# A change to a kernel

A Trainium2 kernel in raw Bass. Each change is traced through the code before it is run; then its result is given, and at the end why.

## The inputs

The reference program's inputs, by name, type and shape:

~~~text
x: float32 [512, 768]
src: int32 [8704]
dst: int32 [8704]
edge_type_3: int32 [8704]
edge_type_4: int32 [8704]
L0_gnn_W1: float32 [768, 6144]
L0_gnn_a_src1: float32 [8, 768]
L0_gnn_a_dst1: float32 [8, 768]
L0_gnn_b1: float32 [6144]
L0_gnn_W2: float32 [6144, 768]
L0_gnn_a_src2: float32 [1, 768]
L0_gnn_a_dst2: float32 [1, 768]
L0_gnn_b2: float32 [768]
L1_gnn_W1: float32 [3, 768, 768]
L1_gnn_q1: float32 [768, 4]
L1_gnn_k1: float32 [768, 4]
L1_gnn_b1: float32 [768]
L1_gnn_W2: float32 [3, 768, 768]
L1_gnn_q2: float32 [768, 1]
L1_gnn_k2: float32 [768, 1]
L1_gnn_b2: float32 [768]
L2_gnn_W1: float32 [4, 768, 768]
L2_gnn_root1: float32 [768, 768]
L2_gnn_b1: float32 [768]
L2_gnn_W2: float32 [4, 768, 768]
L2_gnn_root2: float32 [768, 768]
L2_gnn_b2: float32 [768]
L2_gnn_W3: float32 [4, 768, 768]
L2_gnn_root3: float32 [768, 768]
L2_gnn_b3: float32 [768]
L3_gnn_W1: float32 [768, 768]
L3_gnn_b1: float32 [768]
L3_gnn_W2: float32 [768, 768]
L3_gnn_b2: float32 [768]
~~~

## The kernel

This version passes the check below. Parts that the changes do not touch are left out, as marked.

~~~python
from contextlib import ExitStack
import concourse.bass as bass
import numpy as np
from concourse import mybir
F32 = mybir.dt.float32
F32R = mybir.dt.float32r
BF16 = mybir.dt.bfloat16
F16 = mybir.dt.float16
I16 = mybir.dt.int16
I32 = mybir.dt.int32
ALU = mybir.AluOpType
ACT = mybir.ActivationFunctionType
P = 128
N = 512
D = 768
E = 8704
NB = N // P
KB = D // P
HW = D // 2
HEADS0 = 8
HEADS1 = 4
REL3 = 3
REL4 = 4
CH = E // P
# ... lines 25 to 27 left out
SLOPE = 0.2
# ... lines 29 to 44 left out
    ident = ctx.enter_context(nc.sbuf_tensor("ident", [P, P], F32))
# ... lines 46 to 51 left out
WT_PIECES = 2 * 3
WT_GROUPS = 3 * WT_PIECES // 2
# ... lines 54 to 56 left out
BUCKETS = 8
CHUNKS = CH + BUCKETS - 1
CW = CHUNKS + 1
# ... lines 60 to 71 left out
def count_and_weigh(nc, shared, x, weights, attn1, bias_rows, counts, masks, flag):
    edges, wkq, hidden_bias = shared["edges"], shared["wkq"], shared["hidden_bias"]
    with ExitStack() as ctx:
        def sb(name, shape, dt):
            return ctx.enter_context(nc.sbuf_tensor(name, shape, dt))
        def sem(name):
            return ctx.enter_context(nc.semaphore(name))
# ... lines 79 to 84 left out
        with nc.sbuf_tensor("chunk_hot", [P, CH, CW], F16) as chunk_hot:
# ... lines 86 to 111 left out
        with nc.sbuf_tensor("slot_hot", [P, CH, P], F16) as slot_hot:
# ... lines 113 to 115 left out
        total = sb("total", [P, NB, N], I16)
        part_count = sb("part_count", [P, NB, N], I16)
        with nc.sbuf_tensor("fields_hot", [P, CH, 2, CW], F16) as fields_hot:
# ... lines 119 to 133 left out
        with nc.sbuf_tensor("past", [1, BUCKETS - 1, CW], F32) as past:
# ... lines 135 to 144 left out
        ps = ctx.enter_context(nc.psum_tensor("count_ps", [P, 8, N], F32))
# ... lines 146 to 249 left out
            def copy(dst, src):
                return nc.scalar.activation(dst, src, ACT.Copy)
            def copy_weights(g):
                act.wait_ge(wt_turned, g + 1)
                copy(wt_cols[:, g % 2], ps[:, 4 + g % 2]).then_inc(wt_copied, 1)
# ... lines 255 to 280 left out
        def _(dve):
# ... lines 282 to 323 left out
            for k in range(BUCKETS):
                ins = nc.vector.scalar_tensor_tensor(place_parts[:, k], prefix[:, k // 4, k % 4], bases[:, 3, 3 + k:4 + k],
# ... lines 326 to 342 left out
            for i in range(ROUTE_PIECES):
# ... lines 344 to 347 left out
                for a, field in enumerate((dst_field, src_field)):
                    ins = nc.vector.tensor_tensor(fields_hot[:, part, a].rearrange("p c (s w) -> p c s w", w=2), chunks,
# ... lines 350 to 524 left out
RING = 5
GCN_BANK = (0, 1, 4, 5, 6, 7)
HEAD_STEPS = 20
TURN_BLOCK = 32
W_AT = 84
PIECES = [(0, slice(0, P)), (1, slice(0, 64)), (1, slice(64, P)), (2, slice(0, P)),
# ... lines 531 to 538 stand in the diff
    return max(i for i in range(t) if late_bank(i) == late_bank(t))
def relational_items():
    items = []
    for h in range(HEADS1):
        for s in range(REL3 * NB):
            items.append((h, s, None))
# ... lines 545 to 547 left out
def graph_layers(nc, shared, x, weights, attn0, attn1, attn2, bias_cols, bias_rows, counts, masks, flag, kept, out):
# ... lines 549 to 551 left out
    with ExitStack() as ctx:
        def sb(name, shape, dt):
            return ctx.enter_context(nc.sbuf_tensor(name, shape, dt))
        def sem(name):
            return ctx.enter_context(nc.semaphore(name))
        with nc.sbuf_tensor("last_raw", [P, WT_PIECES, 2, HW], F32) as last_raw:
            pass
        cols_x = sb("cols_x", [P, 2, KB, N], F32R)
        with nc.sbuf_tensor("second_resid", [P, 2, KB * N], F32) as second_resid:
            pass
        wide = [sb("wide0", [P, 2, KB * N], F32R)]
        with nc.sbuf_tensor("first_resid", [P, 2, KB * N], F32) as first_resid:
            pass
        wide += [sb("wide1", [P, 2, KB * N], F32R)]
        with nc.sbuf_tensor("mask_rows", [P, REL3, NB, N], BF16) as mask_rows:
            pass
        wide += [sb("wide2", [P, 2, KB * N], F32R)]
        with nc.sbuf_tensor("fourth_parts", [P, 4, NB, N], I16) as fourth_parts:
            pass
        prob = sb("prob", [P, 2, NB, N], F32R)
        has_first, has_second, tally, ident_b, most, count_ps = shared["carried"]
# ... lines 573 to 578 left out
        multi = sb("multi", [P, NB * D], F32)
        mask = sb("edge_mask", [P, NB, N], BF16)
# ... lines 581 to 586 stand in the diff
        ident = shared["ident"]
        ones = sb("ones", [P, P], F32R)
        sel = sb("sel", [P, 3 * 8], F32R)
# ... lines 590 to 593 left out
        al1 = sb("al1", [P, 2, REL3, HEADS1, NB], F32)
        kc = sb("kc", [P, HEADS1, NB, 2], F32)
        ks = sb("ks", [P, 2, 2, NB], F32)
        ks1 = sb("ks1", [P, 2, REL3, HEADS1, NB], F32)
        mx = sb("mx", [P, NB], F32)
        mx1 = sb("mx1", [P, REL3, HEADS1, NB], F32)
        uv = sb("uv", [P, 2, NB], F32)
        uv1 = sb("uv1", [P, 2, REL3, HEADS1, NB], F32)
        uvc = sb("uvc", [P, REL3 * HEADS1 * NB * 4], F32)
        uv_parts = uvc[:].rearrange("p (m a h r w) -> p r w a h m", m=NB, a=2, h=HEADS1, r=REL3)
        uvc_of = [uvc[:, 64 * r:64 * r + 4 * NB].rearrange("p (m i) -> p m i", i=4) for r in range(REL3)]
        zc = sb("zc", [P, 2, NB], F32)
# ... lines 606 to 619 left out
        vec = multi[:, 1024:1024 + 2 * D].rearrange("p (a f) -> p a f", a=2)
        vec4 = multi[:].rearrange("p (a f) -> p a f", a=NB)
        resid = multi[:].rearrange("p (m f) -> p m f", m=NB)
        scale_bc = multi[:, 1024:].rearrange("p (r n) -> p r n", r=REL4)
        y_tiles = [yt[:, 0], yt[:, 1], multi[:, 2560:2560 + N]]
# ... lines 625 to 630 stand in the diff
        y_ring = [yt[:, 0], yt[:, 1], hv.rearrange("p a n -> p (a n)")[:, 0:N]]
        cnt16 = mask[:].bitcast(I16)
        kq_cols = shared["kq_cols"]
        wt_raw = acc_flat.rearrange("p (i a f) -> p i a f", i=4, a=2)
        wt_cols = [r_den[:], multi[:, 2560:2560 + N]]
        wk_row = wide[2][0:8, :, 0:D]
# ... lines 637 to 644 left out
        ps = ctx.enter_context(nc.psum_tensor("ps", [P, 8, N], F32))
# ... lines 646 to 655 left out
        tile_copied = sem("tile_copied")
# ... lines 657 to 661 left out
        misc_done = sem("misc_done")
        kc_ready = sem("kc_ready")
        uv_ready = sem("uv_ready")
        q_ready = sem("q_ready")
# ... lines 666 to 671 left out
        max_done = sem("max_done")
# ... lines 673 to 684 left out
        alpha_hi = sem("alpha_hi")
        alpha_lo = sem("alpha_lo")
# ... lines 687 to 692 stand in the diff
        wt_copied = sem("late_copied")
        wk_done = sem("late_done")
# ... lines 695 to 727 left out
        step = sem("step")
        vec_in = sem("vec_in")
        cnt_in = sem("cnt_in")
        mask_in = sem("mask_in")
# ... lines 732 to 797 left out
        def _(pool):
# ... lines 799 to 819 left out
            def relation_low(first_tile, first_pass, ahead=None, before={}):
                for r in range(REL3):
                    for u in range(8):
                        n, m = u // 4, u % 4
                        part = slice(n * HW, (n + 1) * HW)
                        if 8 * r + u in before:
                            item_lows(*before[8 * r + u])
                        if ahead is not None and (r, u) == (REL3 - 1, 7):
                            ahead()
                        pool.wait_ge(tile_copied, first_tile + 8 * r + u + 1)
                        low_of(rows[r][:, 1, m, part], hv[:, m % 2], rows[r][:, 0, m, part]).then_inc(rows_low, 1)
                        if m == 3 and first_pass + 2 * r + n not in (38, 39, 44, 45):
                            weights_low(n, 3 * (first_pass + 2 * r + n))
# ... lines 833 to 836 left out
            items = relational_items()
            def item_lows(first, end):
                for i in range(first, end):
                    h, s, c = items[i]
                    pool.wait_ge(x_hi, W_AT + i + 1)
                    if i == EARLY_TILES or c is not None or items[i - 1][2] is not None:
                        pool.wait_ge(x_lo, W_AT + i)
                    if c is None:
                        low_of(prob[:, 1, s % 4, :], y_ring1[i % 3], prob[:, 0, s % 4, :]).then_inc(x_lo, 1)
                        if (h, s) == (HEADS1 - 1, REL3 * NB - 1):
                            weights_low(1, 3 * 39)
                            pool.wait_ge(w_low, 3 * 40)
                    else:
                        f, part = PIECES[2 * h + c]
                        low_of(cols_x[part, 1, f, :], y_ring1[i % 3][part], cols_x[part, 0, f, :]).then_inc(x_lo, 1)
# ... lines 852 to 859 stand in the diff
                if t == 2 * NB - 1:
                    weights_low(0, 3 * 44)
                    weights_low(1, 3 * 45)
            for i in range(8):
                m, part = i // 2, slice(i % 2 * HW, (i % 2 + 1) * HW)
# ... lines 865 to 870 left out
        def _(pe):
            def product(j, m, left, free, value, turned=None, ready=None, bank=None):
                bank = m if bank is None else bank
                if free is not None:
                    pe.wait_ge(free, value)
                for k in range(KB):
                    if turned is not None and m == 0:
                        pe.wait_ge(turn_lo, turned + k + 1)
                    if ready is not None:
                        pe.wait_ge(ready[0], ready[1] + k + 1)
# ... lines 881 to 887 left out
            def turn_small(table, width):
                for m in range(NB):
                    mm = nc.tensor.transpose(ps[0:width, 6, m * P:(m + 1) * P], table[:, m, :], ident[:])
                mm.then_inc(misc_done, 1)
# ... lines 892 to 897 left out
            def spread_uv():
                nc.tensor.matmul(ps[:, 7, :], pick[:, 0:1].to_broadcast([P, P]), alpha[:], start=True, stop=True)
                nc.tensor.matmul(ps[:, 6, :], pick[:, 1:2].to_broadcast([P, P]), alpha[:], start=True, stop=True).then_inc(misc_done, 1)
# ... lines 901 to 1032 left out
            def eighth_head(h, j):
# ... lines 1034 to 1037 left out
                def spread():
# ... lines 1039 to 1068 left out
            nc.tensor.transpose(ps[0:1, 6, 0:P], most[:], ident[:]).then_inc(most_turned, 1)
# ... lines 1070 to 1079 left out
            def turn_last(g):
                turn_weights(g, WT_GROUPS)
            def weigh_last(g):
                weigh_weights(g, WT_GROUPS)
            pe.wait_ge(last_in, 16 * WT_PIECES)
            turn_last(0)
# ... lines 1086 to 1107 stand in the diff
            weigh_last(8)
            def turn_last_weights():
                pe.wait_ge(wk_hi, 2)
                for k in range(KB):
                    mm = nc.tensor.transpose(ps[:, 4, 8 * k:8 * (k + 1)], hv_rows[0:8, k * P:(k + 1) * P], ident[0:8, 0:8])
                mm.then_inc(wk_turned, 1)
            def row_sums(source, weights_of, x_base, first_sem, first_value, units, small=(), dotted=None, late=None):
                for s in range(NB):
# ... lines 1116 to 1120 left out
                    if s == NB - 1:
                        mm.then_inc(misc_done, 1)
# ... lines 1123 to 1184 left out
            def max_round(kc_count, q_count, part):
# ... lines 1186 to 1188 left out
                else:
                    pe.wait_ge(q_ready, q_count)
# ... lines 1191 to 1199 left out
            def attention_columns():
                for m in range(NB):
                    mm = nc.tensor.matmul(ps[:, 5, 24 * m:24 * (m + 1)], alpha[0:112, m * P:(m + 1) * P], sel[0:112, :],
# ... lines 1203 to 1222 stand in the diff
                    pe.wait_ge(x_pre, tile_at((g - 2) // REL3, (g - 2) % REL3 * NB + NB - 1) + 1)
                spread_one(g, 1).then_inc(v_done, 1)
            def spread_u(g):
                pe.wait_ge(vb_ready, 10 + g)
                spread_one(g, 0).then_inc(u_done, 1)
            def relation_tile(t):
                r, n, m = t // 8, t % 8 // 4, t % 4
                slot_of[0] = n
                bank = late_bank(t)
                if t < NB:
                    product(32, m, cols_x, row_read, 4 + m + 1, turned=KB)
                else:
                    product(32 + 2 * r + n, m, cols_x, tile_copied, 64 + bank_before(t) + 1, bank=bank)
            rounds = REL3 * HEADS1
            def weighted_tile(tile):
                g, s = tile // NB, tile % NB
# ... lines 1239 to 1245 stand in the diff
                        pe.wait_ge(agg_read, 48 + 2 * (h - 1))
# ... lines 1247 to 1255 stand in the diff
                begin, end = r == 0 and s == 0, r == REL3 - 1 and s == NB - 1
                for a in range(2):
                    nc.tensor.matmul(ps[:, 4 + h % 2, :], ones[:], prob[:, a, s, :], start=(begin and a == 0), stop=(end and a == 1))
                for c in range(2):
                    f = chunk0 + c
                    for a, b in ((0, 0), (0, 1), (1, 0)):
                        mm = nc.tensor.matmul(ps[:, 2 * (h % 2) + c, :], rows[r][:, a, s, f * P:(f + 1) * P], prob[:, b, s, :],
                                              start=(begin and a + b == 0), stop=(end and a == 1))
                mm.then_inc(p_used, 1)
            for t in range(REL3 * 8):
# ... lines 1266 to 1268 left out
                elif t == 1:
                    pe.wait_ge(alpha_lo, 1)
# ... lines 1271 to 1292 stand in the diff
                    for k in chunks:
                        if m == 0 and k % 2 == 0:
# ... lines 1295 to 1308 left out
            for r in range(REL3):
                for u in range(8):
# ... lines 1311 to 1318 left out
                    if r == 2 and u == 4:
                        pe.wait_ge(uv_ready, 11)
                        turn_small(uvc_of[0], 4)
                    elif r == 2 and u == 5:
                        pe.wait_ge(q_ready, 33)
# ... lines 1324 to 1363 left out
            def edge_sums(number, cnt, back=None, scaled=cols_done, first_back=0):
                pe.wait_ge(cnt_lo, cnt)
                for f in range(KB):
# ... lines 1367 to 1375 left out
                    bank = ps[:, 4 + f % 2, :]
# ... lines 1377 to 1387 left out
            def source_sums(number, cnt, split, banks):
# ... lines 1389 to 1396 left out
                for f in range(KB):
                    bank = ps[:, banks[f], :]
# ... lines 1399 to 1413 left out
            def layer_product(j, left, added, turned=None, ready=None):
                for u in range(8):
                    n, m = u // 4, u % 4
                    slot_of[0] = n
                    product(j + n, m, left, acc_added, added + 4 * n - 4 + m + 1, turned=turned if u == 0 else None,
                            ready=ready if u == 0 else None)
# ... lines 1420 to 1484 left out
        def _(act):
            def copy(dst, src):
                return nc.scalar.activation(dst, src, ACT.Copy)
# ... lines 1488 to 1495 left out
            def copy_tile(j, m, n, q, dst, first=False, lows=None, dots_done=None, direct=False, bank=None):
                bank = m if bank is None else bank
# ... lines 1498 to 1511 left out
            def copy_v1(g):
                act.wait_ge(v_done, g + 1)
                copy(v_sets1[g % 2], ps[:, 6 + g % 2, :]).then_inc(vb_ready, 1)
# ... lines 1515 to 1540 left out
            def copy_weights(first, end, base=0):
                for g in range(first, end):
                    act.wait_ge(wt_turned, base + g + 1)
                    copy(wt_cols[g % 2], ps[:, 4 + g % 2, :]).then_inc(wt_copied, 1)
            def head(h, parity, j_rows, j_out, with_next, with_last):
# ... lines 1546 to 1583 left out
                else:
# ... lines 1585 to 1587 left out
                    copy(wk_row[:, 0, :], ps[0:8, 0:2, :].rearrange("p b n -> p (b n)")[:, 0:D]).then_inc(wk_hi, 1)
# ... lines 1589 to 1597 left out
            for u in range(8):
# ... lines 1599 to 1601 left out
                elif u in (4, 6):
                    act.wait_ge(mask_turned, u - 3)
                    nc.scalar.activation(first_rows(u - 4), turned_masks(u - 4), ACT.Copy, scale=-NEG, bias=NEG).then_inc(mask_act, 1)
            act.wait_ge(mask_turned, NB + 2)
            nc.scalar.activation(mask_rows[:, 2, 0:2], last_masks(0), ACT.Copy, scale=-NEG, bias=NEG).then_inc(mask_act, 1)
# ... lines 1607 to 1618 left out
            for m in range(NB):
                act.wait_ge(acc_added, 64 + NB + m + 1)
# ... lines 1621 to 1635 stand in the diff
                    act.wait_ge(wk_done, 2)
                    copy(hv_rows[0:8, :], ps[0:8, 0:2, :].rearrange("p b n -> p (b n)")[:, 0:D]).then_inc(wk_hi, 1)
# ... lines 1638 to 1647 left out
            split_high(33, 1)
            for m in range(NB):
# ... lines 1650 to 1658 stand in the diff
                    h, s, c = items[i]
                    if c is None:
                        exponential(W_AT + i, i % 2, ks1[:, 1, s // 4, h, s % 4:s % 4 + 1])
# ... lines 1662 to 1664 left out
            def high_item(i):
                if i >= 1:
                    h, s, c = items[i - 1]
                    if c is None:
                        tile = 12 * h + s
# ... lines 1670 to 1676 stand in the diff
                    else:
                        f, part = PIECES[2 * h + c]
# ... lines 1679 to 1681 left out
            def item_steps(first, end):
                for i in range(first, end):
                    result_tile = i < len(items) - 1 and items[i][2] is not None
                    for stage in (high_item, exp_item) if result_tile else (exp_item, high_item):
                        stage(i)
            for r in range(REL3):
# ... lines 1688 to 1715 stand in the diff
                        exponential(140 + 4 * r + s, s % 2, ks1[:, 1, r, 0, s:s + 1])
                    if s >= 1:
                        high(140 + 4 * r + s - 1, y_ring[(4 * r + s - 1) % 3], prob_sets[r % 2][:, 0, s - 1, :])
            act.wait_ge(x_lo, W_AT + len(items) - 2)
            act.dma_start(acc[:, 0:2], attn2.partition_broadcast(P)).then_inc(vec_in, 16)
            act.dma_start(mask[:], masks[1]).then_inc(mask_in, 16)
            for r in range(REL3):
                for u in range(8):
# ... lines 1724 to 1734 left out
                    if r and u == 7:
                        act.wait_ge(max_done, 21 + r)
                        act.dma_start(mask[:], masks[1 + r]).then_inc(mask_in, 16)
# ... lines 1738 to 1860 left out
        def _(dve):
            base, local = [0], [0]
            def mark(ins):
                local[0] += 1
                ins.then_inc(step, 1)
            def wait_steps():
                dve.wait_ge(step, base[0] + local[0])
# ... lines 1868 to 1873 left out
            def copy(dst, src):
                return nc.vector.tensor_copy(dst, src)
# ... lines 1876 to 1884 left out
            def split_tile(q, m, n, dst, dots, dotted=None, direct=False):
                dve.wait_ge(tile_copied, q + 1)
# ... lines 1887 to 1894 left out
                for v, (vector, total) in enumerate(dots):
                    if v >= 2:
                        wait_all_but_one()
                    if n == 0:
                        ins = dot(yt[:, v % 2, 0:HW], tile, vector[:, part], 0.0, al_part[:, v, m:m + 1])
                    else:
                        ins = dot(yt[:, v % 2, 0:HW], tile, vector[:, part], al_part[:, v, m:m + 1], total[:, m:m + 1])
                    ins.then_inc(rows_ready, 1) if v == len(dots) - 1 else mark(ins)
            def source_columns(term, scaled=None, h=0):
                high, low_part = kc[:, h, :, 0], kc[:, h, :, 1]
                mark(nc.vector.tensor_copy(high.bitcast(F32R), term))
                if scaled is not None:
                    nc.vector.tensor_scalar(scaled[0], term, 1.0 - SLOPE, None, ALU.mult)
# ... lines 1908 to 1920 stand in the diff
            def leaky(z):
                wait_steps()
                mark(nc.vector.scalar_tensor_tensor(z, z, SLOPE, z, ALU.mult, ALU.max))
                wait_steps()
            def without_edges(z):
                mark(nc.vector.scalar_tensor_tensor(z, z, 0.01 * NEG, z, ALU.is_gt, ALU.mult))
# ... lines 1927 to 1936 left out
            def exponent(w, slot, source, u, v, first=False):
                if not first:
                    dve.wait_ge(x_mid, w - 1)
                nc.vector.scalar_tensor_tensor(xt[:, slot], u, source, v, ALU.add, ALU.max).then_inc(x_pre, 1)
            def weigh(w, slot, y, count, before=None):
                dve.wait_ge(x_exp, w + 1)
                if before is not None:
                    dve.wait_ge(x_lo, before)
                nc.vector.scalar_tensor_tensor(y, xt[:, slot], 1.0, count, ALU.min, ALU.mult).then_inc(x_mid, 1)
# ... lines 1946 to 1948 left out
            def elu_start(read, slot, y, bank, bias, before, part=slice(0, P)):
                dve.wait_ge(x_lo, before)
                nc.vector.tensor_tensor(y[part], bank[part], r_den[part], ALU.mult).then_inc(agg_read, 1)
                dve.wait_ge(agg_read, read + 1)
                nc.vector.tensor_scalar(xt[part, slot], y[part], bias, 0.0, ALU.add, ALU.min).then_inc(x_pre, 1)
# ... lines 1954 to 2000 left out
            def prob_slot(h, parity, s, with_last=True):
                if s < NB:
                    exponent(h * 10 + s, s % 2, ks[:, parity, 0, s:s + 1], ps[:, 7, :], v_bc[:], first=not with_last and s < 2)
                if 1 <= s <= NB:
                    if s >= 3 and h < HEADS0:
                        dve.wait_ge(den_sum, 3 * h + (s - 2))
                    weigh(h * 10 + (s - 1), (s - 1) % 2, y_tiles[(s - 1) % 2], count16[0][:, s - 1, :],
                          before=None if not with_last and s <= 2 else h * 10 + (s - 2))
# ... lines 2009 to 2015 left out
            def small_uv(h, parity, first=False):
                target = al[:, parity, 1]
# ... lines 2018 to 2139 left out
            def read_denominators(misc, first):
                dve.wait_ge(misc_done, misc)
                bank = ps[:, 5, 0:2 * NB:2]
# ... lines 2143 to 2146 left out
            def add_bias_to_residual(layer, target=resid, bias=b_row):
                dve.wait_ge(res_in, 16 * (2 + layer))
                dve.wait_ge(b_in, 16 * B_ROW_AT[layer])
                for m in range(NB):
                    ins = add(target[:, m, :], target[:, m, :], bias)
# ... lines 2152 to 2190 left out
            def attention_rows(u):
# ... lines 2192 to 2195 left out
                nc.vector.scalar_tensor_tensor(acc[:, m, part], ps[:, FIRST_BANK[i], 0:HW], zc[:, 1, m:m + 1], resid0[:, m, part],
                                               ALU.mult, ALU.add).then_inc(row_read, 1)
                dve.wait_ge(row_read, i + 1)
            def relation_rows(u):
# ... lines 2200 to 2204 left out
                nc.vector.scalar_tensor_tensor(acc[:, m, part], ps[:, LAST_BANK[i], 0:HW], zc[:, 1, m:m + 1], acc[:, m, part],
                                               ALU.mult, ALU.add).then_inc(row_read, 1)
# ... lines 2207 to 2212 left out
            read_denominators(45, True)
            invert_denominators(1)
# ... lines 2215 to 2222 stand in the diff
                mark(nc.vector.tensor_tensor(mx1[:, 0, span], mx1[:, 0, span], mx1[:, 1, span], ALU.max))
                wait_steps()
                mark(nc.vector.tensor_tensor(mx1[:, 0, span], mx1[:, 0, span], mx1[:, 2, span], ALU.max))
                wait_steps()
                without_edges(mx1[:, 0, span])
# ... lines 2228 to 2256 stand in the diff
                dve.wait_ge(p_used, 12 * (h + 1))
                denominators(ps[:, 4 + h % 2, :])
            def start(i):
                h, s, c = items[i]
                if c is None:
                    g = REL3 * h + s // 4
# ... lines 2263 to 2280 left out
            for i in range(len(items) + 1):
                result_tile = i < len(items) - 1 and items[i][2] is not None
                if i < len(items) and not result_tile:
                    start(i)
                if i >= 1:
                    middle(i - 1)
                if result_tile:
# ... lines 2288 to 2293 stand in the diff
                part = slice(n * HW, (n + 1) * HW)
                dve.wait_ge(tile_copied, 88 + 8 * r + u + 1)
                dve.wait_ge(rows_ready, 64 + 8 * r + u)
                for v in range(2):
                    total = al1[:, v, r, 0, m:m + 1]
                    start = 0.0 if n == 0 else al_part[:, v, m:m + 1]
                    ins = dot(dot_scratch[v], ps[:, m, 0:HW], acc[:, v, part], start, al_part[:, v, m:m + 1] if n == 0 else total)
                    ins.then_inc(rows_ready, 1) if v else mark(ins)
# ... lines 2302 to 2323 left out
            def read_rows(r, units):
                for u in units:
                    n, m = u // 4, u % 4
                    part = slice(n * HW, (n + 1) * HW)
                    bank = ps[:, (8 * r + u) % RING, 0:HW]
                    dve.wait_ge(row_done, 8 + 8 * r + u + 1)
                    if r == 0:
                        copy(acc[:, m, part], bank).then_inc(row_read, 1)
                    else:
                        add(acc[:, m, part], acc[:, m, part], bank).then_inc(row_read, 1)
            dve.wait_ge(vec_in, 160)
# ... lines 2335 to 2341 stand in the diff
                    product_dots(r, u)
                    if r == 2 and u == 7:
                        probabilities(0, 2, 3)
                    if r and u == 4 - r:
                        dve.wait_ge(rows_ready, 64 + 8 * r + u + 1)
                        relation_logits(r - 1, 70 + 2 * (r - 1) + 1, 21 + r, 140)
                        if r == 2:
                            greatest(1)
                            mark(relation_parts(0, mx[:]))
                            relation_parts(1, mx[:]).then_inc(uv_ready, 1)
                dve.wait_ge(rows_ready, 72 + 8 * r)
                scale_sources(r, 1)
            source_columns(al1[:, 0, 2, 0])
            probabilities(0, 3)
# ... lines 2356 to 2362 stand in the diff
            sub(mx1[:, 1, 0], mx1[:, 1, 0], mx[:]).then_inc(fade_in, 1)
            relation_parts(2, mx[:]).then_inc(uv_ready, 1)
# ... lines 2365 to 2377 left out
            nc.vector.tensor_tensor(mx1[:, 1, 0], mx1[:, 1, 0], zc[:, 1], ALU.mult).then_inc(fade_scaled, 1)
# ... lines 2379 to 2385 left out
            def edge_tiles(number, scale, dst, banks=(4, 5) * 3):
                for f in range(KB + 1):
                    t = number * KB + f
                    if f < KB:
# ... lines 2390 to 2392 left out
                        nc.vector.tensor_tensor(xt[:, f % 2], ps[:, banks[f], :], scale, ALU.mult).then_inc(y_done, 1)
                    if f >= 1:
                        dve.wait_ge(y_hi, t)
                        sub(dst[:, 1, f - 1, :], xt[:, (f - 1) % 2], f32(dst[:, 0, f - 1, :])).then_inc(y_lo, 1)
# ... lines 2397 to 2413 left out
            for layer in range(3):
                for r in range(REL4):
# ... lines 2416 to 2430 left out
                    else:
                        dve.wait_ge(cnt_in, 16 * 17)
                        for m in range(NB):
                            ins = add(cnt16[:, m, m * P:(m + 1) * P], cnt16[:, m, m * P:(m + 1) * P], ident[:])
# ... lines 2435 to 2475 left out
def kernel(**inputs):
# ... lines 2477 to 2507 left out
    masks = nc.dram_tensor("masks", [4, P, NB, N], BF16).ap()
# ... lines 2509 to 2517 left out
~~~

## The check

Each version is built for the chip and then run in the instruction-level simulator with its race detector on. The run must end, and the outputs must be finite and agree with the reference within bounds. A version can fail by a data race, a semaphore race, a deadlock, NaN or inf, wrong values, a read of memory that it has not written, or a refusal by the build. The simulator fills memory that was never written with NaN and refuses most reads of bytes that still belong to an earlier tile.

## Change 1, to the kernel above

~~~diff
--- before.py
+++ after.py
@@ -531,8 +531,15 @@
           (3, slice(0, P)), (4, slice(0, 64)), (4, slice(64, P)), (5, slice(0, P))]
 def tile_at(h, s):
     return W_AT + 12 * h + s + 2 * max(h - 1, 0) + (1 if h and s > 6 else 0) + (1 if h and s > 9 else 0)
-LATE = 20
-ITEM_SPAN = [(0, 3), (3, 6), (6, 8), (8, 10), (10, 11)]
+LATE = 8
+FIRST_SUM = 10
+RELATION_ORDER = [(r, 0) for r in range(REL3)] + [(r, h) for h in range(1, HEADS1) for r in range(REL3)]
+SPREAD_BANK = (7, 4, 6, 7, 4, 5, 5, 5, 5, 5, 5, 5)
+SPREAD_AT = {2: 2, 3: 3, 4: 4, 5: 5, 11: 6, 12: 7, 13: 8, 14: 9, 15: 10, 16: 11}
+SUM_AT = {t: t - FIRST_SUM if t < 18 else t - 12 for t in (10, 11, 12, 13, 14, 15, 16, 17, 20, 21, 22, 23)}
+STEPS_AT = {8: (0, 2), 9: (2, 3), 10: (3, 5), 11: (5, 6), 12: (6, 7), 13: (7, 8), 14: (8, 9), 15: (9, 10), 16: (10, 11), 17: (11, 12),
+            21: (12, 13), 22: (13, 14), 23: (14, 15)}
+LOWS_BEFORE = {12: (4, 5), 13: (5, 6), 14: (6, 7), 15: (7, 8), 16: (8, 9), 17: (9, 10), 18: (10, 11), 22: (11, 12), 23: (12, 13)}
 def late_bank(t):
     return 2 + t % 2 if t >= LATE else t % NB
 def bank_before(t):
@@ -581,6 +588,8 @@
         xt = sb("xt", [P, 2, N], F32)
         yt = sb("yt", [P, 2, N], F32)
         v_bc = sb("v_bc", [P, N], F32)
+        with nc.sbuf_tensor("alpha0", [P, N], F32R) as alpha0:
+            pass
         r_den = sb("r_den", [P, N], F32)
         den_cols = sb("den_cols", [P, N // TURN_BLOCK], F32)
         alpha = sb("alpha", [P, N], F32R)
@@ -625,6 +634,9 @@
         acc_flat = acc.rearrange("p m f -> p (m f)")
         cols = acc_flat.rearrange("p (k n) -> p k n", k=KB)
         mask2 = acc_flat[:, 2048:].bitcast(BF16).rearrange("p (m n) -> p m n", m=NB)
+        mask3 = [part.bitcast(BF16).rearrange("p (m n) -> p m n", m=2) for part in (v_bc[:], acc_flat[:, 3 * N:4 * N])]
+        relation_masks = [[mask[:, m, :] for m in range(NB)], [mask2[:, m, :] for m in range(NB)],
+                          [mask3[m // 2][:, m % 2, :] for m in range(NB)]]
         v_sets1 = [acc_flat[:, N * i:N * (i + 1)] for i in range(2)]
         uv_sets2 = [(r_den[:], v_bc[:]), (acc_flat[:, 2 * D:2 * D + N], acc_flat[:, 2 * D + N:2 * D + 2 * N])]
         y_ring1 = [yt[:, 0], yt[:, 1], acc_flat[:, 2 * N:3 * N]]
@@ -687,6 +699,10 @@
         alpha_cols = sem("alpha_cols")
         spread_done = sem("spread_done")
         mask2_in = sem("mask2_in")
+        mask3_in = sem("mask3_in")
+        uv0_ready = sem("uv0_ready")
+        uv0_turned = sem("uv0_turned")
+        uv0_copied = sem("uv0_copied")
         wt_in = [sem(f"late_in{i}") for i in range(4)]
         last_in = sem("last_in")
         wt_turned = sem("late_turned")
@@ -852,8 +868,8 @@
                         if 2 * h + c < 3:
                             pool.wait_ge(x_lo, W_AT + i + 1)
                             part_low(0, 3 * 38, 2 * h + c)
-            relation_low(64, 34, before={21: (4, 5), 22: (5, 7), 23: (7, 9)})
-            item_lows(9, len(items))
+            relation_low(64, 34, before=LOWS_BEFORE)
+            item_lows(LOWS_BEFORE[23][1], len(items))
             relation_low(88, 40, ahead=lambda: probability_low(0))
             for t in range(1, REL3 * NB):
                 probability_low(t)
@@ -1086,22 +1102,22 @@
             turn_last(1)
             pe.wait_ge(acc_added, 70)
             weigh_last(0)
-            turn_last(2)
             pe.wait_ge(kc_ready, 9)
             turn_source()
-            weigh_last(1)
-            turn_last(3)
+            turn_last(2)
             pe.wait_ge(q_ready, 17)
             spread_source()
-            for g in range(2, 5):
+            for g in range(1, 4):
                 weigh_last(g)
                 turn_last(g + 2)
             pe.wait_ge(uv_ready, 9)
             turn_small(uvc_of[0], 4)
+            weigh_last(4)
+            pe.wait_ge(q_ready, 18)
+            spread_uv()
+            turn_last(6)
             weigh_last(5)
             turn_last(7)
-            pe.wait_ge(q_ready, 18)
-            spread_uv()
             weigh_last(6)
             turn_last(8)
             weigh_last(7)
@@ -1203,20 +1219,25 @@
                                           start=True, stop=True)
                 mm.then_inc(alpha_cols, 1)
             def spread_relation(i):
-                r, h = i // HEADS1, i % HEADS1
+                r, h = RELATION_ORDER[i]
                 if i >= 2:
-                    pe.wait_ge(max_done, 9 + i - 1)
+                    pe.wait_ge(max_done, 9 + max([k + 1 for k in range(i) if SPREAD_BANK[k] == SPREAD_BANK[i]] + [2 if i == 5 else 0]))
                 v = 8 * r + h
-                nc.tensor.matmul(ps[:, (7, 4)[i % 2], :], sel[0:112, v:v + 1].to_broadcast([112, P]), alpha[0:112, :],
+                nc.tensor.matmul(ps[:, SPREAD_BANK[i], :], sel[0:112, v:v + 1].to_broadcast([112, P]), alpha[0:112, :],
                                  start=True, stop=True).then_inc(spread_done, 1)
+            def turn_first_uv():
+                pe.wait_ge(uv0_ready, 1)
+                for m in range(NB):
+                    mm = nc.tensor.transpose(ps[0:48, 6, m * P:(m + 1) * P], uvc[:, 48 * m:48 * (m + 1)], ident[:])
+                mm.then_inc(uv0_turned, 1)
             def turn_all_uv():
                 pe.wait_ge(uv_ready, 10)
                 for m in range(NB):
-                    mm = nc.tensor.transpose(ps[0:48, 6, m * P:(m + 1) * P], uvc[:, 48 * m:48 * (m + 1)], ident[:])
+                    mm = nc.tensor.transpose(ps[0:48, 5, m * P:(m + 1) * P], uvc[:, 48 * m:48 * (m + 1)], ident[:])
                 mm.then_inc(misc_done, 24)
             def spread_one(g, w):
                 v = 2 * g + w
-                return nc.tensor.matmul(ps[:, 6 + g % 2, :], sel[:, v:v + 1].to_broadcast([P, P]), alpha[:],
+                return nc.tensor.matmul(ps[:, 6 + g % 2, :], sel[:, v:v + 1].to_broadcast([P, P]), alpha0[:] if g < REL3 else alpha[:],
                                         start=True, stop=True)
             def spread_v(g):
                 if g >= 2:
@@ -1239,7 +1260,8 @@
                 h, r = g // REL3, g % REL3
                 if s == 0:
                     if g == 0:
-                        pe.wait_ge(tile_copied, 64 + 18)
+                        pe.wait_ge(tile_copied, 64 + LATE - 2)
+                        pe.wait_ge(max_done, 14)
                     if r == 0 and h == 1:
                         pe.wait_ge(tile_copied, 88)
                     elif r == 0 and h >= 2:
@@ -1247,9 +1269,9 @@
                         pe.wait_ge(rd_done, 8 + h - 1)
                     if h == 0:
                         pe.wait_ge(rows_low, 8 * r + NB)
-                elif s == 1 and g + 2 < rounds:
+                elif s == 1 and g + 2 < rounds and g != 1:
                     spread_v(g + 2)
-                elif s == 2 and g + 2 < rounds:
+                elif s == 2 and g + 2 < rounds and g != 1:
                     spread_u(g + 2)
                 pe.wait_ge(x_lo, tile_at(h, r * NB + s) + 1)
                 chunk0 = (0, 1, 3, 4)[h]
@@ -1271,22 +1293,29 @@
                     spread_relation(0)
                     attention_columns()
                     spread_relation(1)
-                elif t < rounds:
-                    spread_relation(t)
-                elif t == 16:
+                elif t == 6:
+                    turn_first_uv()
+                elif t == 7:
+                    pe.wait_ge(uv0_copied, 1)
+                    spread_v(0)
+                elif t == 8:
+                    spread_u(0)
+                    pe.wait_ge(max_done, 13)
+                    spread_v(1)
+                elif t == 9:
+                    spread_u(1)
+                elif t == 19:
                     turn_all_uv()
-                elif t == 17:
+                if t in SPREAD_AT:
+                    spread_relation(SPREAD_AT[t])
+                if t in SUM_AT:
+                    weighted_tile(SUM_AT[t])
+                if t == 20:
                     pe.wait_ge(q_ready, 30)
-                    spread_v(0)
-                elif t == 18:
-                    spread_u(0)
-                    spread_v(1)
-                elif t == 19:
-                    spread_u(1)
-                if LATE <= t < 23:
-                    weighted_tile(2 * (t - LATE))
-                    weighted_tile(2 * (t - LATE) + 1)
-            for tile in range(2 * (23 - LATE), NB * rounds):
+                    spread_v(3)
+                elif t == 21:
+                    spread_u(3)
+            for tile in range(NB * REL3, NB * rounds):
                 weighted_tile(tile)
             def first_product(j, tiles, chunks):
                 for m in tiles:
@@ -1621,15 +1650,15 @@
                 copy(rows[0][:, 0, m, :], acc[:, m, :]).then_inc(rows_top, 1)
             copy_weights(0, 2, WT_GROUPS)
             copy_rows(41, 2)
-            copy_weights(2, 7, WT_GROUPS)
+            copy_weights(2, 6, WT_GROUPS)
             copy_rows(43, 4)
-            copy_weights(7, 8, WT_GROUPS)
             copy_v(44)
+            copy_weights(6, 7, WT_GROUPS)
             for s in range(NB + 1):
                 if s < NB:
                     exponential(80 + s, s % 2, ks[:, 0, 1, s:s + 1])
-                if s == 0:
-                    copy_weights(8, 9, WT_GROUPS)
+                if s < 2:
+                    copy_weights(7 + s, 8 + s, WT_GROUPS)
                 if s >= 1:
                     high(80 + s - 1, y_tiles[(s - 1) % 2], prob[:, 0, s - 1, :])
                 if s == 2:
@@ -1650,9 +1679,11 @@
                 block_root(0, m)
             act.dma_start(mask[:], masks[1]).then_inc(mask_in, 16)
             keep(0)
+            act.dma_start(mask3[0], masks[3][:, 0:2]).then_inc(mask3_in, 16)
             turn(KB)
             act.wait_ge(kept_out, 16)
             act.dma_start(acc_flat[:, 2048:].bitcast(BF16).rearrange("p (m n) -> p m n", m=NB), masks[2]).then_inc(mask2_in, 16)
+            act.dma_start(mask3[1], masks[3][:, 2:4]).then_inc(mask3_in, 16)
             items = relational_items()
             def exp_item(i):
                 if i < len(items):
@@ -1670,7 +1701,7 @@
                         if tile >= NB:
                             act.wait_ge(p_used, tile - NB + 1)
                         high(W_AT + i - 1, y_ring1[(i - 1) % 3], prob[:, 0, s % 4, :])
-                        if s % 4 == 3 and tile // 4 + 2 < REL3 * HEADS1:
+                        if s % 4 == 3 and tile // 4 + 2 < REL3 * HEADS1 and tile // 4 not in (0, 1):
                             copy_v1(tile // 4 + 2)
                         if (h, s) == (HEADS1 - 1, REL3 * NB - 1):
                             split_high(39, 1)
@@ -1688,28 +1719,36 @@
                 for u in range(8):
                     n, m = u // 4, u % 4
                     t = 8 * r + u
-                    if t == 7:
-                        act.wait_ge(max_done, 13)
-                        act.dma_start(mask[:], masks[3]).then_inc(mask_in, 16)
+                    if t == 2:
+                        act.wait_ge(max_done, 10)
                         for i in range(REL3):
                             act.dma_start(count16[i], counts[SLOT3 + i]).then_inc(cnt_in, 16)
                     copy_tile(32 + 2 * r + n, m, n, 64 + t, rows[r], lows=t, dots_done=64, bank=late_bank(t))
                     if m == 3 and t < 19:
                         split_high(34 + 2 * r + n, n)
-                    elif t == 12:
-                        nc.scalar.activation(mx[:, 0:1], mx[:, 0:1], ACT.Exp, scale=0.0)
+                    elif t == 5:
+                        nc.scalar.activation(zc[:, 1, 0:1], mx[:, 0:1], ACT.Exp, scale=0.0)
                     if t == 0:
                         act.wait_ge(alpha_done, 1)
                         copy(alpha[0:48, :], ps[0:48, 6, :]).then_inc(alpha_hi, 1)
-                    if t == 16:
+                    elif t == 6:
+                        act.wait_ge(uv0_turned, 1)
+                        copy(alpha0[0:48, :], ps[0:48, 6, :]).then_inc(uv0_copied, 1)
+                    elif t == 7:
+                        copy_v1(0)
+                    elif t == 8:
+                        copy_v1(1)
+                    elif t == 11:
+                        copy_v1(2)
+                    elif t == 19:
                         act.wait_ge(misc_done, 69)
                         nc.scalar.activation(alpha[64:112, :], alpha[64:112, :].bitcast(F32), ACT.Copy, scale=0.0)
-                        copy(alpha[0:48, :], ps[0:48, 6, :]).then_inc(q_ready, 12)
-                    elif t == 17 or t == 18:
-                        copy_v1(t - 17)
-                    elif t >= 19:
-                        item_steps(*ITEM_SPAN[t - 19])
-            item_steps(ITEM_SPAN[-1][1], len(items) + 1)
+                        copy(alpha[0:48, :], ps[0:48, 5, :]).then_inc(q_ready, 12)
+                    elif t == 20:
+                        copy_v1(3)
+                    if t in STEPS_AT:
+                        item_steps(*STEPS_AT[t])
+            item_steps(STEPS_AT[23][1], len(items) + 1)
             def exponentials(r, first=0, end=NB + 1):
                 for s in range(first, end):
                     if s < NB:
@@ -1908,13 +1947,14 @@
                     nc.vector.tensor_scalar(scaled[1], term, SLOPE, None, ALU.mult)
                 wait_steps()
                 sub(low_part, term, high).then_inc(kc_ready, 1)
-            def maxima(misc, total, done, tiles=None, bank=7, spread=misc_done, mask=mask):
+            def maxima(misc, total, done, tiles=None, bank=7, spread=misc_done, mask=relation_masks[0], scratch=None):
                 if tiles is not None:
                     dve.wait_ge(x_lo, tiles)
                 dve.wait_ge(spread, misc)
                 nc.vector.memset(waited[:], 0.0)
                 for m in range(NB):
-                    ins = nc.vector.tensor_tensor_reduce(out=(xt, yt)[m // 2][:, m % 2], in0=ps[:, bank, :], in1=mask[:, m, :], scale=1.0,
+                    ins = nc.vector.tensor_tensor_reduce(out=(xt, yt)[m // 2][:, m % 2] if scratch is None else scratch[m],
+                                                         in0=ps[:, bank, :], in1=mask[m], scale=1.0,
                                                          scalar=-3.0e38, op0=ALU.add, op1=ALU.max, accum_out=total[:, m:m + 1])
                 ins.then_inc(max_done, 1)
                 dve.wait_ge(max_done, done)
@@ -2215,8 +2255,7 @@
             block_norm(0, attention_rows, order=BLOCK_ORDER)
             dve.wait_ge(acc_ready, NB)
             turn(KB)
-            def relation_uv(heads):
-                span = slice(0, heads)
+            def relation_uv(span, ready):
                 z, target = mx1[:, :, span], al1[:, 1, :, span]
                 mark(add(z, z, target))
                 leaky(z)
@@ -2228,29 +2267,39 @@
                 for r in range(REL3):
                     ins = u_and_v(target[:, r], mx1[:, 0, span], uv1[:, 0, r, span], uv1[:, 1, r, span],
                                   [uv_parts[:, r, w, a, span] for w in range(2) for a in range(2)])
-                    ins.then_inc(uv_ready, 1) if r == REL3 - 1 else mark(ins)
+                    ins.then_inc(ready, 1) if r == REL3 - 1 else mark(ins)
             def scale_sources(r, heads):
                 span = slice(0, heads)
                 for i, by in enumerate((1.0 - SLOPE, SLOPE)):
                     nc.vector.tensor_scalar(ks1[:, i, r, span], al1[:, 0, r, span], by, None, ALU.mult)
             dve.wait_ge(alpha_hi, 1)
             sub(alpha[64:112, :], ps[0:48, 6, :], f32(alpha[0:48, :])).then_inc(alpha_lo, 1)
-            for i in range(REL3 * HEADS1):
-                r, h = i // HEADS1, i % HEADS1
-                if r == 1:
+            def relation_maxima(i):
+                r, h = RELATION_ORDER[i]
+                if r == 0:
+                    dve.wait_ge(mask_in, 32)
+                elif r == 1:
                     dve.wait_ge(mask2_in, 16)
                 else:
-                    dve.wait_ge(mask_in, 32 + 8 * r)
-                maxima(i + 1, mx1[:, r, h], 10 + i, 84, bank=(7, 4)[i % 2], spread=spread_done, mask=mask2 if r == 1 else mask)
-                if i == 0:
-                    dve.wait_ge(alpha_cols, 1)
-                    by_side = ps[:, 5, 0:24 * NB].rearrange("p (m r s h) -> p s r h m", m=NB, r=REL3, s=2)
-                    for s in range(2):
-                        mark(copy(al1[:, s], by_side[:, s]))
-                    wait_steps()
-                    for s, by in enumerate((1.0 - SLOPE, SLOPE)):
-                        mark(nc.vector.tensor_scalar(ks1[:, s], al1[:, 0], by, None, ALU.mult))
-            relation_uv(HEADS1)
+                    dve.wait_ge(mask3_in, 32)
+                maxima(i + 1, mx1[:, r, h], 10 + i, 84, bank=SPREAD_BANK[i], spread=spread_done, mask=relation_masks[r],
+                       scratch=[mx[:, m:m + 1].to_broadcast([P, N]) for m in range(NB)] if i > 4 else None)
+            mark(nc.vector.memset(uvc[:], 0.0))
+            mark(nc.vector.memset(alpha0[:].bitcast(F32), 0.0))
+            relation_maxima(0)
+            dve.wait_ge(alpha_cols, 1)
+            by_side = ps[:, 5, 0:24 * NB].rearrange("p (m r s h) -> p s r h m", m=NB, r=REL3, s=2)
+            for s in range(2):
+                mark(copy(al1[:, s], by_side[:, s]))
+            wait_steps()
+            for s, by in enumerate((1.0 - SLOPE, SLOPE)):
+                mark(nc.vector.tensor_scalar(ks1[:, s], al1[:, 0], by, None, ALU.mult))
+            relation_maxima(1)
+            relation_maxima(2)
+            relation_uv(slice(0, 1), uv0_ready)
+            dve.wait_ge(uv0_ready, 1)
+            relation_maxima(3)
+            relation_maxima(4)
             dve.wait_ge(cnt_in, 64)
             items = relational_items()
             def head_denominators(h):
@@ -2288,6 +2337,10 @@
                     start(i)
                 if 2 <= i < EARLY_TILES + 2:
                     low(W_AT + i - 2, y_ring1[(i - 2) % 3], prob[:, 1, i - 2, :], prob[:, 0, i - 2, :])
+                if 3 <= i < 10:
+                    relation_maxima(i + 2)
+                if i == 9:
+                    relation_uv(slice(1, HEADS1), uv_ready)
             dot_scratch = [acc_flat[:, i:i + HW] for i in (2 * D + 2 * N, 2 * D)]
             def product_dots(r, u):
                 n, m = u // 4, u % 4
@@ -2335,7 +2388,7 @@
             for r in range(REL3):
                 for u in range(8):
                     if r and u == 0:
-                        dve.wait_ge(mask_in, 16 * (3 + r))
+                        dve.wait_ge(mask_in, 16 * (2 + r))
                         source_columns(al1[:, 0, r - 1, 0])
                     if r == 2 and u == 6:
                         probabilities(0, 0, 2)
@@ -2356,7 +2409,7 @@
             probabilities(1)
             read_denominators(79, True)
             read_rows(0, range(NB))
-            dve.wait_ge(mask_in, 16 * 6)
+            dve.wait_ge(mask_in, 16 * 5)
             relation_logits(2, 80, 24, 148)
             read_rows(0, range(NB, 8))
             greatest(2)
~~~

### Trace

1. Hunks in order.
   - Constants: `LATE = 8`, plus the tables for spreads, sums, steps and lows.
   - `alpha0` allocated and released just before `r_den`, so it can share those bytes.
   - `mask3` in `v_bc` and `acc_flat[1536:2048]`; `relation_masks`.
   - Four new semaphores.
   - Pool order (`LOWS_BEFORE`).
   - PE order of the last weight groups.
   - `spread_relation` banks 7,4,6,7,4,5...; `turn_first_uv` in bank 6; `turn_all_uv` in bank 5; `spread_one` reads `alpha0` for g<3.
   - `weighted_tile` waits and the PE loop.
   - ACT weight copies, `mask3` DMAs, `copy_v1` places, `count16` loads, table warm-up, steps.
   - DVE `maxima` scratch, `relation_uv` split in two, maxima inside the item loop.
   - `mask_in` values.

2. Weight groups. PE order is now turn 0, 1, weigh 0, source turn, turn 2, source spread, then (weigh 1, turn 3), (2, 4), (3, 5), uv turn, weigh 4, uv spread, turn 6, weigh 5, turn 7, weigh 6, turn 8, weigh 7, weigh 8. Each turn g still follows weigh g-2, so `wt_cols[g % 2]` is free. ACT copies 0-1, rows 41, copies 2-5, rows 43, v 44, copy 6, then 7 and 8 at s=0 and 1. Copy 5 needs turn 5, which needs weigh 3 and so copy 3. Copy 6 needs turn 6, after `spread_uv`, whose q_ready 18 comes from `copy_rows(43, 4)`. No cycle, and the misc_done order (source turn, source spread, uv turn, uv spread) is unchanged.

3. Product banks. With `LATE = 8`, tiles 0-7 use t%4, later ones 2 + t%2. Tile 8 waits on tile 6, tile 9 on 7, tile 10 on 8, through `bank_before`. Sums for h=0 write banks 0, 1 and 4. The last tiles in banks 0 and 1 are 4 and 5; `pe.wait_ge(tile_copied, 64 + LATE - 2)` is 70, met after tile 5. Bank 4 is last read by maxima 4, whose done value is 14, and that is waited for. Closed.

4. Spread banks. i=2 waits only for 9. Is bank 6 free? It held the alpha rows, read by ACT (`alpha_hi`) and DVE (`alpha_lo`), and PE waits `alpha_lo` 1 at t=1. i=3 waits 10, i=4 waits 11. i=5 waits 11, which DVE posts after the bank 5 `by_side` copies and their `wait_steps()`. i=6 waits 15, i=11 waits 20; each is the previous bank 5 reader. `turn_first_uv` follows `uv0_ready`, after maxima 2 has read bank 6. `spread_v(1)` in bank 7 waits 13, maxima 3. Closed.

5. `alpha0` under `r_den`. DVE memsets all 128 partitions, marked, and `relation_uv` drains the steps in `leaky` before `uv0_ready`. ACT fills rows 0-47 after `uv0_turned`; rows 48-127 are zero. Column `2 * g + w` matches the (h r w) order in `uvc`, whose unwritten columns are zeroed first. The last read is `spread_u(2)`, inside weighted tile 2. Does DVE write `r_den` earlier? `head_denominators` waits `p_used` 12 for h=0, after that. The old `wt_cols[0]` reader, weigh 8, lies in the previous layer's chain, before the block norm. Closed.

6. Masks. `v_bc` holds 2048 bytes, exactly two bf16 rows of 512; `acc_flat` 1536-2047 likewise. It lies between `y_ring1[2]` (1024-1535) and `mask2` (2048 on). The second half is loaded after `kept_out`, like `mask2`. DVE waits `mask3_in` 32, the full count of both DMAs. The `mask_in` total loses one load: values 48, 64, 80 match `16 * (2 + r)` and `16 * 5`. The default `mask=relation_masks[0]` suits `in1=mask[m]`.

7. Item loop start. PE t=7 does `spread_v(0)`, ACT t=7 copies it, PE t=8 does `spread_u(0)`, then waits 13. DVE reaches maxima 3 and 4 with only spreads at t=3 and t=4. ACT steps 0-1 at t=8, 2 at t=9, 3-4 at t=10. DVE i=2 lows item 0, so weighted tile 0 at PE t=10 is met. DVE i=3 runs maxima 5, spread at t=5. Item 4 needs u_done 2, from PE t=9.

8. Middle trips. DVE i=4 ends in maxima 6, waiting for the spread at PE t=11. PE t=11 needs tile 9 copied, which needs nothing later. That spread stands before weighted tile 1, which contains `spread_v(2)`; ACT t=11 copies it and then runs step 5, whose start follows maxima 6. DVE i=5 needs spread 7 at PE t=12, after tile 10 is copied; weighted tile 2 then needs vb_ready 12 from ACT t=11. Pool, before tile 12's low, waits for high 4, issued at ACT t=11. The pattern shifts by one to i=9, where maxima 11 needs PE t=16 and the second `relation_uv` runs; ACT step 10 at t=16 then finds start 10. Weighted tile 4 at t=14 needs rows_low 12, which Pool reaches once tile 11 is lowered. No cycle.

9. Last trips. t=19: bank 5 is turned after `uv_ready` 10, hence after maxima 11; ACT copies it and gives q_ready. t=20: weighted tile 8 waits rows_low 20, tile 19's low; then `spread_v(3)`. t=21: weighted tile 9 calls `spread_v(4)`, bank 6, waiting for item 11's x_pre; then `spread_u(3)` waits vb_ready 13, from `copy_v1(3)` at ACT t=20. ACT step 12 needs start 12, fed by u_done 4, then high 11 copies v 4. PE t=22 takes `spread_u(4)` with vb_ready 14. Semaphore order stays 3 then 4. h=1 uses bank 5 only after q_ready 30. Closed.

10. Scratch in `mx`. For i>4 the elementwise output is a step-0 view of one `mx` column, 512 elements, so the Trainium skill's exact write count holds. It gives no rule against a repeated engine destination. The four columns are distinct and `dve.wait_ge(max_done, done)` separates calls. ACT reads `mx` at t=5, and maxima 5 follows x_exp increments ACT makes from t=8. The `zc` write at t=5 comes after `max_done` 10, hence after the block norm's reads. `xt` and `yt` serve maxima 0-4 only, before the items.

11. `count16` now loads at t=2 after `max_done` 10 rather than 13. What shares its bytes is left out. DVE's earlier work is behind that wait, but PE could be at tile 2 instead of tile 7, so this stays open without printed evidence of harm.

12. Weighing. No printed line leads to a fault. The riskiest new access is `alpha0` in the bytes of `r_den`, closed by `dve.wait_ge(p_used, 12 * (h + 1))`. Residual risks are the step-0 output at the build and the earlier `count16` load. The forecast is a pass.

Verdict before the run: it passes the check (chance of passing: 77 in 100).

### Result

The version was refused by the build.

~~~text
AssertionError: ISA TENSOR_TENSOR_REDUCE_ADD_MAX output 0 (mx): the access pattern [[4, 128], [0, 512]] ([step, count] pairs, steps in elements) names some elements more than once. No semaphore wait can go between two writes of one instruction, and bass does not define which of them stays (an accumulating DMA loses additions). Name each element once, or split the instruction into several, each waiting for the one before to complete.
  line 1899, in graph_layers: @block.vector
  line 2341, in _: relation_maxima(i + 2)
  line 2285, in relation_maxima: maxima(i + 1, mx1[:, r, h], 10 + i, 84, bank=SPREAD_BANK[i], spread=spread_done, mask=relation_masks[r],
  line 1956, in maxima: ins = nc.vector.tensor_tensor_reduce(out=(xt, yt)[m // 2][:, m % 2] if scratch is None else scratch[m],
~~~

## Trying a fix

The build refuses output 0 of `tensor_tensor_reduce`: `[0, 512]` names one `mx` element 512 times in each of 128 partitions, where `4` is the partition step. The first such call is `relation_maxima(i + 2)` at i = 3, so maxima 5; the changed `scratch=` list with `to_broadcast([P, N])` sets it off. Step 10 accepted this form. A repair needs 512 distinct elements that nobody uses. `xt` serves: after `middle(i - 1)`, slot `(i - 1) % 2` stays idle until `start(i + 1)`, while ACT has the other slot. For maximum j = i + 2 that slot is `(j + 1) % 2`, free once `x_mid` reaches `W_AT + j - 2`. Its four passes share one slot, so each must wait for the one before. No other printed output is broadcast.

~~~diff
--- before.py
+++ after.py
@@ -1954,5 +1954,8 @@
                 nc.vector.memset(waited[:], 0.0)
                 for m in range(NB):
-                    ins = nc.vector.tensor_tensor_reduce(out=(xt, yt)[m // 2][:, m % 2] if scratch is None else scratch[m],
+                    if scratch is not None and m >= 1:
+                        mark(ins)
+                        wait_steps()
+                    ins = nc.vector.tensor_tensor_reduce(out=(xt, yt)[m // 2][:, m % 2] if scratch is None else scratch,
                                                          in0=ps[:, bank, :], in1=mask[m], scale=1.0,
                                                          scalar=-3.0e38, op0=ALU.add, op1=ALU.max, accum_out=total[:, m:m + 1])
@@ -2283,6 +2286,8 @@
                 else:
                     dve.wait_ge(mask3_in, 32)
+                if i > 4:
+                    dve.wait_ge(x_mid, W_AT + i - 2)
                 maxima(i + 1, mx1[:, r, h], 10 + i, 84, bank=SPREAD_BANK[i], spread=spread_done, mask=relation_masks[r],
-                       scratch=[mx[:, m:m + 1].to_broadcast([P, N]) for m in range(NB)] if i > 4 else None)
+                       scratch=xt[:, (i + 1) % 2] if i > 4 else None)
             mark(nc.vector.memset(uvc[:], 0.0))
             mark(nc.vector.memset(alpha0[:].bitcast(F32), 0.0))
~~~

Every output now has 512 distinct elements and no new bytes are allocated. The `x_mid` wait puts the first write behind the last read of the slot, `wait_steps()` separates the four passes, and the closing `max_done` wait precedes the next `start`. All added waits count earlier DVE work, so they add no cycle. What remains is that `middle` likely raises `x_mid` once per item, and a second fault in the change, such as the early `count16` load, may have been hidden by the build error. Chance of passing: 72 in 100.

The patched version passed the check.

The run confirms that with `scratch=xt[:, (i + 1) % 2]` the version builds and passes; it was not run on a chip. The patch cures the fault. It gives up separate outputs for the four passes of maxima 5 to 11, which now wait for one another. That `middle` raises `x_mid` once per item was a guess at left-out lines; no run tested that wait or the `wait_steps()` calls alone.

## Why change 1 failed

The rule comes from the message: an instruction's output must name each element once, because no semaphore wait fits between two writes of one instruction. A read operand may repeat, as the `to_broadcast` operands of the printed matmuls do. Before the change every call of `maxima` wrote whole rows of `xt` and `yt`, one for each `m`, so each output had distinct elements and the four outputs did not overlap.

On a chip. The build refuses this version, so no program exists and nothing reaches a chip.

The trace in hindsight. Step 10 went wrong. It saw that the output was "a step-0 view of one `mx` column, 512 elements" and closed on "the Trainium skill's exact write count holds. It gives no rule against a repeated engine destination." The count rule settles how many elements are written, here 512; whether they are distinct is a separate question. Step 12 then kept the operand only as a residual risk, and its "No printed line leads to a fault" is false: the printed `scratch=` list is such a line.

The printed code had enough to raise the doubt: `to_broadcast` on an `out=` gives step 0 with count 512, while the other printed uses of `to_broadcast` are matmul operands that are only read. The Trainium skill's page "DMA: Bandwidth & Descriptors" asks that one DMA name each destination element once and allows a source to repeat, on the same ground that the message gives. Step 1 listed only "`maxima` scratch", without its shape.

The `count16` load that step 11 left open stands in the patched version, which passed the check with it. The order of the maxima inside the item loop, traced in steps 7 and 8, is likewise kept there.

To carry over. When a change gives an instruction a new output view, write out its `[step, count]` pairs and see that they name each element once. A step of 0 with a count above 1, as a broadcast view has, is one way to break this, and this build refuses it, though the element count matches.
